# A change to a kernel

A Trainium2 kernel in raw Bass. Each change is traced through the code before it is run; then its result is given, and at the end why.

## The kernel

This version passes the check below. Parts that the changes do not touch are left out, as marked.

~~~python
import concourse.bass as bass
from concourse import mybir
from contextlib import ExitStack
F32 = mybir.dt.float32
F32R = mybir.dt.float32r
ALU = mybir.AluOpType
ACT = mybir.ActivationFunctionType
AX = mybir.AxisListType
def layer_program(nc, x, ctx_in, w1, b1, w2, b2, g1, beta1, g2, beta2, g3, beta3,
                  w_gate, w_up, w_down, out):
    P = 128
    B, S, D = x.shape
    SC = ctx_in.shape[1]
    DFF = w1.shape[1]
    FI = w_gate.shape[0]
    T = 2
    ROWS = T * P
    KC = D // P
    FC = DFF // P
    HALVES = S // ROWS
    PAIRS = B * HALVES
    BLK = 16
    FB = FI // BLK
    XB = D // BLK
    GH = FI // 2
    IC = -(-FI // P)
    IW = IC * P
    TAIL = FI - (IC - 1) * P
    UN = IC
    EPS = 1e-5
    SCALE = float(D) ** -0.5
    TOP = D * SCALE
    LIFT = 2.0 ** 22
    LIFT_MIN = 2.0 ** 22 + 1.0
    SIXTH = 1.0 / 6.0
    SIXTH_UP = SIXTH * (1.0 + 3.5 * 2.0 ** -24)
    SIXTH_DOWN = SIXTH - 2.0 ** -25
    SCALE_MIN = 1e-12
    es = ExitStack()
    with es:
        def sb(name, shape, dt=F32):
            return es.enter_context(nc.sbuf_tensor(name, shape, dt))
        def sem(name):
            return es.enter_context(nc.semaphore(name))
# ... lines 45 to 50 left out
        wd_hi = sb("wd_hi", [P, IC, D], F32R)
        wd_lo = sb("wd_lo", [P, IC, D], F32R)
# ... lines 53 to 55 left out
        def late(i):
            return w_raw[:, T * i:T * (i + 1), :]
        def late_d(i):
            return wd_flat[:, T * D * i:T * D * (i + 1)].rearrange("p (t d) -> p t d", t=T)
# ... lines 60 to 120 left out
        ha = sb("ha", [P, T, IW])
        hq = sb("hq", [P, T, IW])
        h_amax = sb("h_amax", [P, T, IW // BLK])
        h_div = sb("h_div", [P, T, IW // BLK])
        h_rec = sb("h_rec", [P, T, IW // BLK])
        h_neg = sb("h_neg", [P, T, IW // BLK])
        hqT_hi = sb("hqT_hi", [P, T, IW], F32R)
        hqT_lo = sb("hqT_lo", [P, T, IW], F32R)
        x2 = sb("x2", [P, T, D])
        w2_raw = ((hh[:].rearrange("p t w -> p (t w)").rearrange("p (f d) -> p f d", d=D), 0, T * IC // 2),
                  (xa[:], T * IC // 2, FC))
        st = [sb(f"st{i}", [P, T, 9]) for i in range(5)]
        mv = [sb(f"mv{i}", [P, T, 2]) for i in range(5)]
        rs = [sb(f"rs{i}", [P, T]) for i in range(5)]
        nm = [sb(f"nm{i}", [P, T]) for i in range(5)]
        R = es.enter_context(nc.psum_tensor("R", [P, 4 * 512], F32))
        h_abs = R[:, 0:FI]
        TR = [es.enter_context(nc.psum_tensor(f"TR{i}", [P, 512], F32)) for i in range(2)]
        O = [es.enter_context(nc.psum_tensor(f"O{i}", [P, 512], F32)) for i in range(2)]
        def bank(i):
            return R[:, 512 * i:512 * (i + 1)]
        g1_in, beta1_in, rows2_in, rows3_in, cols_in = (sem(n) for n in (
            "g1_in", "beta1_in", "rows2_in", "rows3_in", "cols_in"))
        cols_turned, cols_set = sem("cols_turned"), sem("cols_set")
        w1_in, w2_in, gate_in, up_in, wd_in = (sem(n) for n in ("w1_in", "w2_in", "gate_in", "up_in", "wd_in"))
        const_set = sem("const_set")
        waits_passed = sem("waits_passed")
        table_set, first_table = sem("table_set"), sem("first_table")
        ident_zeroed = sem("ident_zeroed")
        ident_set = sem("ident_set")
        shift2_set, shift_hi_set, shift_parts_set = sem("shift2_set"), sem("shift_hi_set"), sem("shift_parts_set")
        b1_turned, b1_fold_set = sem("b1_turned"), sem("b1_fold_set")
        ctx_vals_set = sem("ctx_vals_set")
        pad_set = sem("pad_set")
        w1_hi_set, w1_lo_set = sem("w1_hi_set"), sem("w1_lo_set")
        w2_hi_set, w2_lo_set = sem("w2_hi_set"), sem("w2_lo_set")
        wq_amax, wq_div, wq_rec, wq_neg = sem("wq_amax"), sem("wq_div"), sem("wq_rec"), sem("wq_neg")
        wq_scaled, wq_abs, wq_lifted, wq_grid = sem("wq_scaled"), sem("wq_abs"), sem("wq_lifted"), sem("wq_grid")
        wq_set, wq_tail, wq_turned = sem("wq_set"), sem("wq_tail"), sem("wq_turned")
        wq_hi, wq_lo = sem("wq_hi"), sem("wq_lo")
        xin_in = [sem(f"xin_in{i}") for i in range(2)]
        xres_in = [sem(f"xres_in{i}") for i in range(2)]
        ctx_rows_in = sem("ctx_rows_in")
        ln_stat = [sem(f"ln_stat{i}") for i in range(5)]
        ln_aggr = [sem(f"ln_aggr{i}") for i in range(5)]
        ln_eps = sem("ln_eps")
        ln_rstd = [sem(f"ln_rstd{i}") for i in range(5)]
        ln_shift = [sem(f"ln_shift{i}") for i in range(5)]
        ln_out = [sem(f"ln_out{i}") for i in range(5)]
        y0_turned, y0T_set = sem("y0_turned"), sem("y0T_set")
        scores_full, scores_diag = sem("scores_full"), sem("scores_diag")
        exp_full, exp_diag, masked = sem("exp_full"), sem("exp_diag"), sem("masked")
        pv_done = sem("pv_done")
        rsum1_set, z1_set = sem("rsum1_set"), sem("z1_set")
        y1_set = sem("y1_set")
        n1_turned, y1T_set = sem("n1_turned"), sem("y1T_set")
        ctx_turned, ctxT_set, ctx_hi_set, ctx_lo_set = sem("ctx_turned"), sem("ctxT_set"), sem("ctx_hi_set"), sem("ctx_lo_set")
        cross_scores, cmax_set, cexp_set = sem("cross_scores"), sem("cmax_set"), sem("cexp_set")
# ... lines 179 to 194 left out
        x2_out = [sem(f"x2_out{i}") for i in range(2)]
        x_v = x.rearrange("b (h t p) d -> b h p t d", h=HALVES, t=T)
        out_v = out.rearrange("b (h t p) d -> b h p t d", h=HALVES, t=T)
        A, F, Q = 1, 2, 3
        FF2_CUT = 5 * FC // 8
        FF2_TURN = FC // 4
        FIRST = 3
        HEAD = 3
        DIAG, FULL = 2, 3
        TURNED = 2 * 512
        def wait(eng, s, b, h, lag, k, j):
            mul, add = HALVES * k, k * (h - lag) + j
            if isinstance(b, int):
                if mul * b + add > 0:
                    eng.wait_ge(s, min(mul * b + add, k * PAIRS))
            else:
                assert FIRST * mul + add > 0
                eng.wait_ge(s, b * mul + add)
        def wait_alone(eng, s, b, h, lag, k, j):
            wait(eng, s, b, h, lag, k, j)
            eng.sem_inc(waits_passed, 1)
        def wait_batch(eng, s, b, k, j):
            if isinstance(b, int):
                if k * b + j > 0:
                    eng.wait_ge(s, min(k * b + j, k * B))
            else:
                assert FIRST * k + j > 0
                eng.wait_ge(s, b * k + j)
        def live(b, h, lag):
            return not isinstance(b, int) or 0 <= HALVES * b + h - lag < PAIRS
        def slots(eng, slot, start):
            for n in range(start, HALVES * FIRST):
                slot(n // HALVES, n % HALVES)
            with eng.Fori(FIRST, B - 1) as b:
                for h in range(HALVES):
                    slot(b, h)
            for n in range(PAIRS - HALVES, PAIRS + Q + 2):
                slot(n // HALVES, n % HALVES)
        def blocks(ap):
            return ap.rearrange("p (n k) -> p n k", k=BLK)
        def per_block(ap, n):
            return ap.unsqueeze(2).to_broadcast([P, n, BLK])
        NG = 2 * UN // 3 + KC
        def w_group(g):
            if g < 4:
                return w_raw[:, 3 * g:3 * g + 3, :].rearrange("p u d -> p (u d)"), 3 * D
            return wd_raw[:, g - 4, :], FI
        W_BASE = (0, 1024, 0, 1024, 1024, 0)
        def w_dest(g, hi):
            src = R[:, W_BASE[g]:W_BASE[g] + IW]
            if g < 4:
                m, u = g // 2, 3 * (g % 2)
                dst = (gu_hi if hi else gu_lo)[:, :, m, P * u:P * (u + 3)]
                return dst, src.rearrange("p (c r) -> p c r", c=KC)
            dst = (wd_hi if hi else wd_lo)[:, :, P * (g - 4):P * (g - 3)]
            return dst, src.rearrange("p (c r) -> p c r", c=IC)
        def w_upper(act, g):
            dst, src = w_dest(g, True)
            act.wait_ge(wq_turned, g + 1)
            act.activation(dst, src, ACT.Copy).then_inc(wq_hi, 1)
        block = es.enter_context(nc.Block())
        @block.sync
        def _(sp):
            def load_x(b, h, par):
                sp.dma_start(x_in[par][:], x_v[b, h]).then_inc(xin_in[par], 16)
            load_x(0, 0, 0)
            r = 0
            for v in (b1, g1, beta1, g2, beta2):
                n = v.shape[0] // P
                sp.dma_start(col_rows[r:r + n, :], v.rearrange("(c p) -> c p", p=P)).then_inc(cols_in, 16)
                r += n
            def load_ffn(w, m, w_in):
                UF = (UN - 1) * P
                sp.dma_start(w_raw[:, UN * m:UN * m + UN - 1, :],
                             w[0:UF, :].rearrange("(u p) d -> p u d", p=P)).then_inc(w_in, 16)
                sp.dma_start(w_raw[0:TAIL, UN * m + UN - 1, :], w[UF:FI, :]).then_inc(w_in, 16)
            def load_row(v, row, row_in):
                sp.dma_start(row[:], v.partition_broadcast(P)).then_inc(row_in, 16)
# ... lines 273 to 290 left out
            def slot(b, h):
                first = isinstance(b, int) and HALVES * b + h == 0
                nb, nh = (b, 1) if h == 0 else (b + 1, 0)
                if not isinstance(nb, int) or 2 < HALVES * nb + nh < PAIRS:
# ... lines 295 to 314 left out
        def _(pool):
# ... lines 316 to 325 left out
            def w_scaled(g):
                raw, width = w_group(g)
                n = width // BLK
                pool.wait_ge(wq_rec, g + 1)
                if g >= 2:
                    pool.wait_ge(wq_grid, g - 1)
                pool.tensor_tensor(blocks(hs[:, g % 2, 0:width]), blocks(raw),
                                   per_block(h_rec[:, g % 2, 0:n], n), ALU.mult).then_inc(wq_scaled, 1)
            def w_unscaled(g):
                width = w_group(g)[1]
                n, r = width // BLK, g % 2
                pool.wait_ge(wq_grid, g + 1)
                pool.wait_ge(wq_neg, g + 1)
                if g >= 2:
                    pool.wait_ge(wq_turned, g - 1)
                pool.tensor_tensor(blocks(hq[:, r, 0:width]), blocks(ha[:, r, 0:width]),
                                   per_block(h_neg[:, r, 0:n], n), ALU.mult).then_inc(wq_set, 1)
                if g >= NG - KC:
                    pool.memset(hq[:, r, FI:IW], 0.0).then_inc(wq_tail, 1)
            def shift2_row_set():
                pool.wait_ge(rows2_in, 16 * 3)
                pool.tensor_tensor(shift2_row[:], beta2_row[:], b2_row[:], ALU.add).then_inc(shift2_set, 1)
                pool.wait_ge(shift2_set, 1)
            def w2_lower():
                for i, (raw, f0, f1) in enumerate(w2_raw):
                    pool.wait_ge(w2_hi_set, i + 1)
                    pool.tensor_tensor(w2_lo[:, f0:f1, :], raw, w2_hi[:, f0:f1, :].bitcast(F32),
                                       ALU.subtract).then_inc(w2_lo_set, 1)
            def power(i, b, h, lag, ts):
                k = T // len(ts)
                t0 = ts[0]
                wait(pool, ln_aggr[i], b, h, lag, T, t0 + len(ts))
                pool.tensor_tensor(rs[i][:, t0:t0 + len(ts)], mv[i][:, t0:t0 + len(ts), 1],
                                   neg_half[:, 0:len(ts)], ALU.pow).then_inc(ln_rstd[i], 1)
            def scale_h(b, h, t):
                wait(pool, hq_rec, b, h, Q, T, t + 1)
                wait(pool, hq_grid, b, h, Q + 1, T, t + 1)
                pool.tensor_tensor(blocks(hs[:, t, 0:FI]), blocks(hh[:, t, 0:FI]),
                                   per_block(h_rec[:, t, 0:FB], FB), ALU.mult).then_inc(hq_scaled, 1)
            def unscale_h(b, h, t):
                wait(pool, hq_grid, b, h, Q, T, t + 1)
                wait(pool, hq_turned, b, h, Q + 1, T, t + 1)
                pool.tensor_tensor(blocks(hq[:, t, 0:FI]), blocks(ha[:, t, 0:FI]),
                                   per_block(h_div[:, t, 0:FB], FB), ALU.mult).then_inc(hq_set, 1)
            def gain_rows(b, h, lag, t, i, n, y, g_row, y_set):
                wait(pool, ln_out[i], b, h, lag, T, t + 1)
                pool.tensor_tensor(y, n[:, t, :], g_row[:], ALU.mult).then_inc(y_set, 1)
            def context_values(b):
                wait_batch(pool, ctx_rows_in, b, 32, 32)
                wait_batch(pool, ctx_lo_set, b, 1, 0)
                pool.tensor_tensor(ctx_vals[:], ctx_rows[:], beta1_row[:], ALU.add).then_inc(ctx_vals_set, 1)
            def masks(b, h):
                wait_alone(pool, exp_diag, b, h, 0, 1, 1)
                v = e_diag[:, P:3 * P].rearrange("p (i q) -> p i q", i=2)
                pool.affine_select(out=v, in_=v, compare_op=ALU.is_ge, fill=0.0, base=0,
                                   pattern=[[0, 2], [1, P]], channel_multiplier=-1).then_inc(masked, 1)
            def h_lower_last(b, h):
                wait(pool, h_hi_set, b, h, F, 4, 4)
                pool.tensor_tensor(hT_lo[:, 6:8, :], hT[:, 6:8, :], hT_hi[:, 6:8, :].bitcast(F32),
                                   ALU.subtract).then_inc(h_lo_last, 1)
            def residual(b, h):
                pool.wait_ge(xres_in[h], b * 16)
                wait(pool, x1_set, b, h, F + 1, T, T)
                for t in range(T):
                    pool.tensor_tensor(xb[:, t, :], x_res[h][:, t, :], beta3_row[:],
                                       ALU.add).then_inc(xb_set, 1)
            def y_rows(b, h, norm1, t):
                if norm1:
                    gain_rows(b, h, A, t, 1, z1, y1[:, t, :], g1_row, y1_set)
                else:
                    gain_rows(b, h, F, t, 2, z2, y2[t][:], g2_row, y2_set)
            def slot(b, h):
# ... lines 398 to 405 left out
                if f1:
                    power(4, b, g, F, (0,))
                    power(3, b, g, F, (1,))
                    if isinstance(b, int) and HALVES * b + h == Q:
                        w_unscaled(5)
                    scale_x(b, g, 0)
# ... lines 412 to 415 left out
                if f:
                    y_rows(b, h, False, 0)
                    y_rows(b, h, False, 1)
                if f1:
                    scale_x(b, g, 1)
# ... lines 421 to 425 left out
                if f:
                    residual(b, h)
                if live(b, h, 0) and h == 0:
                    context_values(b)
                if q:
                    scale_h(b, h, 0)
                if f:
                    h_lower_last(b, h)
                if a:
                    y_rows(b, h, True, 0)
                    y_rows(b, h, True, 1)
                if live(b, h + 1, 0):
                    power(0, b, h + 1, 0, (0, 1))
                if q:
                    unscale_h(b, h, 0)
                    scale_h(b, h, 1)
                if a:
                    power(2, b, h, A, (0, 1))
                if f:
                    power(3, b, h, F, (0,))
            def gamma3(b, h, t):
                wait(pool, ln_out[3], b, h, F, T, t + 1)
                pool.tensor_tensor(z3[:, t, :], z3[:, t, :], g3_row[:], ALU.mult).then_inc(y3_set, 1)
            def x1_sum(b, h, t):
                wait(pool, y3_set, b, h, F, T, t + 1)
                wait(pool, xb_set, b, h, F, T, t + 1)
                wait(pool, x2_set, b, h, Q + 1, T, t + 1)
                pool.tensor_tensor(x1[(h - F) % 2][:, t, :], z3[:, t, :], xb[:, t, :], ALU.add).then_inc(x1_set, 1)
            def scale_x(b, h, t):
                wait(pool, xq_rec, b, h, F, T, t + 1)
                pool.tensor_tensor(blocks(xs[:, t, :]), blocks(xn[:, t, :]),
                                   per_block(x_rec[:, t, :], XB), ALU.mult).then_inc(xq_scaled, 1)
            def unscale_x(b, h, t):
                wait(pool, xq_grid, b, h, F, T, t + 1)
                wait(pool, xq_turned, b, h, Q, T, t + 1)
                pool.tensor_tensor(blocks(xq[:, t, :]), blocks(xa[:, t, :]),
                                   per_block(x_div[:, t, :], XB), ALU.mult).then_inc(xq_set, 1)
            def head():
                power(0, 0, 0, 0, (0, 1))
# ... lines 465 to 472 left out
                pool.wait_ge(g1_in, 16)
                y_rows(0, 1, True, 0)
                y_rows(0, 1, True, 1)
                w_unscaled(1)
                w_scaled(2)
# ... lines 478 to 482 left out
                w_scaled(3)
                y_rows(1, 0, False, 0)
                power(1, 1, 0, A, (0, 1))
                y_rows(1, 0, False, 1)
# ... lines 487 to 504 left out
        def _(act):
# ... lines 506 to 508 left out
            act.wait_ge(cols_turned, 1)
            act.activation(cols[:], TR[0][:, 0:FC + 4 * KC], ACT.Copy).then_inc(cols_set, 1)
            act.wait_ge(cols_set, 1)
            def w_abs(g):
                width = w_group(g)[1]
                act.wait_ge(wq_scaled, g + 1)
                if g >= 2:
                    act.wait_ge(wq_set, g - 1)
                act.activation(ha[:, g % 2, 0:width], hs[:, g % 2, 0:width], ACT.Abs,
                               scale=LIFT).then_inc(wq_abs, 1)
            def w1_upper():
                act.wait_ge(w1_in, 16)
                for k in range(KC):
                    act.activation(w1_hi[:, k, :], w1_raw[:, k, :], ACT.Copy,
                                   scale=g2_col[:, k:k + 1]).then_inc(w1_hi_set, 1)
            def w2_upper(i):
                raw, f0, f1 = w2_raw[i]
                act.wait_ge(w2_in, 16 * 2)
                act.activation(w2_hi[:, f0:f1, :], raw, ACT.Copy).then_inc(w2_hi_set, 1)
            def shift2_upper():
                act.wait_ge(shift2_set, 1)
                for p in (0, 32):
                    act.activation(shift_parts[p:p + 1, :], shift2_row[p:p + 1, :],
                                   ACT.Copy).then_inc(shift_hi_set, 1)
            def norm(i, b, h, lag, t, k, src, dst):
                j = (t // (T // k)) + 1
                wait(act, ln_rstd[i], b, h, lag, k, j)
                wait(act, ln_shift[i], b, h, lag, k, j)
                act.activation(dst, src, ACT.Identity, bias=nm[i][:, t:t + 1],
                               scale=rs[i][:, t:t + 1]).then_inc(ln_out[i], 1)
            def xT_upper(b, h, t):
                wait(act, xq_turned, b, h, Q, T, t + 1)
                wait(act, up_done, b, h, Q + 1, 2 * T, 2 * t + 2)
                act.activation(xqT_hi[:, t, :], TR[0][:, 0:KC * P], ACT.Copy).then_inc(xqT_hi_set, 1)
            def silu(b, h, t, ss):
                for s in ss:
                    wait(act, gate_done, b, h, Q, 2 * T, 2 * t + s + 1)
                    wait(act, hq_scaled, b, h, Q + 1, T, t + 1)
                    act.activation(hh[:, t, GH * s:GH * (s + 1)], bank(2 * s)[:, 0:GH],
                                   ACT.Silu).then_inc(silu_set, 1)
            def abs_h(b, h, t):
                wait(act, hq_scaled, b, h, Q, T, t + 1)
                if t == 0:
                    wait(act, h_set, b, h, Q, 2 * T, 2 * T - 1)
                else:
                    wait(act, hq_grid, b, h, Q, T, 1)
                act.activation(h_abs, hs[:, t, 0:FI], ACT.Abs, scale=LIFT).then_inc(hq_abs, 1)
            def abs_x(b, h, t):
                wait(act, xq_scaled, b, h, F, T, t + 1)
                act.activation(xa[:, t, :], xs[:, t, :], ACT.Abs, scale=LIFT).then_inc(xq_abs, 1)
            def relu(b, h, js):
                for j in js:
                    wait(act, ff1_done, b, h, F, 4, j + 1)
                    for c in (2 * j, 2 * j + 1):
                        act.activation(hT[:, c, :], bank(j)[:, ROWS * (c % 2):ROWS * (c % 2 + 1)],
                                       ACT.Relu, bias=b1_fold[:, c:c + 1]).then_inc(relu_set, 1)
            def relu_upper(b, h, js):
                for j in js:
                    wait(act, relu_set, b, h, F, FC, 2 * j + 2)
                    act.activation(hT_hi[:, 2 * j:2 * j + 2, :], hT[:, 2 * j:2 * j + 2, :],
                                   ACT.Copy).then_inc(h_hi_set, 1)
            def hT_upper(b, h, t):
                wait(act, hq_turned, b, h, Q, T, t + 1)
                act.activation(hqT_hi[:, t, :], R[:, TURNED:TURNED + IW], ACT.Copy).then_inc(hqT_hi_set, 1)
            def warm(b, h, func, n):
                wait(act, table_set, b, h, Q, 2, n)
                act.activation(table_word[:], neg_half[:, 0:1], func).then_inc(table_set, 1)
            def norm_x(b, h):
                act.wait_ge(xin_in[h], b * 16 + 16)
                if h == 0:
                    wait(act, pv_done, b, h, A, T, T)
                for t in range(T):
                    norm(0, b, h, 0, t, 1, x_in[h][:, t, :], y0[:, T * h + t, 0:D])
            def affine_turned(b, h, lag, turned, yT, g_col, beta_col, done):
                wait(act, turned, b, h, lag, 1, 1)
                for c in range(KC):
                    act.activation(yT[:, c, :], TR[1][:, ROWS * c:ROWS * (c + 1)], ACT.Identity,
                                   bias=beta_col[:, c:c + 1], scale=g_col[:, c:c + 1]).then_inc(done, 1)
            def exp_scores(b, h):
                wait(act, scores_diag, b, h, 0, 1, 1)
                act.activation(e_diag[:, P:4 * P], bank(DIAG)[:, P:4 * P], ACT.Exp, bias=neg_top[:],
                               scale=SCALE).then_inc(exp_diag, 1)
            def exp_rest(b, h):
                if h == 1:
                    wait_batch(act, scores_full, b, 1, 1)
                    act.activation(e_full[:], bank(FULL), ACT.Exp, bias=neg_top[:], scale=SCALE).then_inc(exp_full, 1)
            def context(b):
                wait_batch(act, ctx_turned, b, 1, 1)
                act.activation(ctxT[:], TR[0][:, 0:KC * SC].rearrange("p (c s) -> p c s", c=KC),
                               ACT.Copy, scale=SCALE).then_inc(ctxT_set, 1)
                wait_batch(act, ctx_vals_set, b, 1, 1)
                act.activation(ctx_hi[:], ctx_vals[:], ACT.Copy, scale=2.0).then_inc(ctx_hi_set, 1)
            def exp_cross(b, h):
                wait(act, cmax_set, b, h, A, 1, 1)
                for t in range(T):
                    twice = TR[1][:, SC * t:SC * (t + 1)].unsqueeze(1).to_broadcast([P, 2, SC])
                    act.activation(ce[:, t, :, :], twice, ACT.Exp, bias=cmax_neg[:, t:t + 1],
                                   accum_out=csum[:, t:t + 1]).then_inc(cexp_set, 1)
            def copy_y0T(b, h):
                wait(act, y0_turned, b, h, 0, 1, 1)
                act.activation(y0T[:, :, ROWS * h:ROWS * (h + 1)],
                               TR[1][:].rearrange("p (c r) -> p c r", c=KC), ACT.Copy).then_inc(y0T_set, 1)
            def y2T_upper(b, h):
                wait(act, n2_turned, b, h, F, 1, 1)
                act.activation(y2T_hi[:], TR[1][:].rearrange("p (c r) -> p c r", c=KC),
                               ACT.Copy).then_inc(y2T_hi_set, 1)
            def cp_upper(b, h):
                wait(act, cp_turned, b, h, A, 1, 1)
                act.activation(cpT[:], TR[1][:, 0:ROWS], ACT.Copy).then_inc(cp_hi_set, 1)
            def slot(b, h):
                a, f, q = live(b, h, A), live(b, h, F), live(b, h, Q)
# ... lines 620 to 646 left out
                if q:
                    warm(b, h, ACT.Silu, 0)
                    if isinstance(b, int) and HALVES * b + h == Q:
                        w_upper(act, 5)
                    xT_upper(b, h, 0)
# ... lines 652 to 660 left out
                    xT_upper(b, h, 1)
                    silu(b, h, 0, (1,))
                if a:
                    norm(1, b, h, A, 0, 1, z1[:, 0, :], z1[:, 0, :])
                    norm(1, b, h, A, 1, 1, z1[:, 1, :], z1[:, 1, :])
                if f:
                    relu_upper(b, h, (3,))
                if q:
                    silu(b, h, 1, (0,))
                if a:
                    affine_turned(b, h, A, n1_turned, y1T, g1_col, beta1_col, y1T_set)
                if q:
                    silu(b, h, 1, (1,))
                    abs_h(b, h, 0)
                    warm(b, h, ACT.Exp, 1)
                if a:
                    exp_cross(b, h)
                    cp_upper(b, h)
                if q:
                    hT_upper(b, h, 0)
                if front and h == 0:
                    context(b)
                if q:
                    abs_h(b, h, 1)
                if a:
                    norm(2, b, h, A, 0, 1, z2[:, 0, :], z2[:, 0, :])
                    norm(2, b, h, A, 1, 1, z2[:, 1, :], z2[:, 1, :])
            def head():
                norm_x(0, 0)
                copy_y0T(0, 0)
                exp_scores(0, 0)
                w_abs(0)
                context(0)
                norm_x(0, 1)
                w_abs(1)
                copy_y0T(0, 1)
                w1_upper()
# ... lines 698 to 739 left out
        def _(pe):
            mm = nc.tensor.matmul
            def turn(o, i):
                return nc.tensor.transpose(o, i, ident[:])
# ... lines 744 to 747 left out
            def w_turn(g, relus, exps, fulls):
                pe.wait_ge(wq_set, g + 1)
                if g >= 4:
                    pe.wait_ge(wq_tail, g - 3)
                before = max((i + 1 for i in range(g) if W_BASE[i] == W_BASE[g]), default=0)
                if before > 0:
                    pe.wait_ge(wq_hi, before)
                    pe.wait_ge(wq_lo, before)
                for s, n in ((relu_set, relus), (exp_diag, exps), (exp_full, fulls)):
                    if n > 0:
# ... lines 758 to 766 left out
            def fold_b1(j):
                if j == 0:
                    pe.wait_ge(w1_in, 16)
                    pe.wait_ge(cols_set, 1)
                    pe.wait_ge(ctxT_set, 1)
                for f in (2 * j, 2 * j + 1):
                    for k in range(KC):
                        last = mm(TR[0][:, f:f + 1], w1_raw[:, k, P * f:P * (f + 1)], beta2_col[:, k:k + 1],
                                  start=(k == 0), stop=(k == KC - 1))
                if f == FC - 1:
                    last.then_inc(b1_turned, 1)
            def ready_for_ff1(b, h):
                n = HALVES * b + h if isinstance(b, int) else None
                if n == F:
                    pe.wait_ge(w1_hi_set, KC)
                    pe.wait_ge(w1_lo_set, KC)
                    pe.wait_ge(b1_fold_set, 1)
                    pe.wait_ge(wq_lo, 1)
                if n == F + 1:
                    pe.wait_ge(wq_lo, 3)
            def ready_for_scores(b, h):
                n = HALVES * b + h if isinstance(b, int) else None
                if n == 2:
                    pe.wait_ge(wq_lo, 2)
                if n == 3:
                    pe.wait_ge(wq_lo, 5)
            def ready_for_ff2(b, h):
                if isinstance(b, int) and HALVES * b + h == F:
                    for s, n in ((w2_hi_set, 2), (w2_lo_set, 2), (shift_parts_set, 1)):
                        pe.wait_ge(s, n)
            def ready_for_gate_up(b, h):
                if isinstance(b, int) and HALVES * b + h == Q:
                    pe.wait_ge(wq_hi, NG)
                    pe.wait_ge(wq_lo, NG)
            def turn_xq(b, h, t):
                wait(pe, xq_set, b, h, Q, T, t + 1)
                if h == 1 and t == 0:
                    wait_batch(pe, ctxT_set, b, 1, 1)
                for c in range(KC):
                    last = turn(TR[0][:, P * c:P * (c + 1)], xq[:, t, P * c:P * (c + 1)])
                last.then_inc(xq_turned, 1)
# ... lines 808 to 826 left out
            def turn_rows(b, h, lag, n, out_bank, done):
                for c in range(KC):
                    for t in range(T):
                        last = turn(out_bank[:, ROWS * c + P * t:ROWS * c + P * (t + 1)],
                                    n(t)[:, P * c:P * (c + 1)])
                last.then_inc(done, 1)
# ... lines 833 to 843 left out
            def scores_rest(b, h):
                q0 = ROWS * h
                if h == 1:
                    for key in range(T):
                        for c in range(KC):
                            last = mm(bank(FULL)[:, ROWS * key:ROWS * (key + 1)], y0T[:, c, P * key:P * (key + 1)],
                                      y0T[:, c, q0:q0 + ROWS], start=(c == 0), stop=(c == KC - 1))
                    last.then_inc(scores_full, 1)
            def values(b, h, t):
                half = 1 - h
                if t == 0:
# ... lines 855 to 857 left out
                    wait(pe, z2_set, b, h, F, T, T)
                else:
                    wait(pe, z3_set, b, h, F + 1, T, T)
                lhs = []
# ... lines 862 to 866 left out
                for i, (key, e) in enumerate(lhs):
                    last = mm(O[t][:, 0:D + 1], e, y0[:, key, :], start=(i == 0), stop=(i == len(lhs) - 1))
                last.then_inc(pv_done, 1)
            def ff1(b, h, fs):
# ... lines 871 to 876 left out
                    wait(pe, exp_diag, b, h, 0, 1, 1)
                    if h == 1:
                        wait_batch(pe, exp_full, b, 1, 1)
                for f in fs:
                    o = bank(f // 2)[:, ROWS * (f % 2):ROWS * (f % 2 + 1)]
                    cols = slice(P * f, P * (f + 1))
                    for c in range(KC):
                        mm(o, w1_hi[:, c, cols], y2T_hi[:, c, :], start=(c == 0), stop=False)
                        mm(o, w1_hi[:, c, cols], y2T_lo[:, c, :], start=False, stop=False)
                        last = mm(o, w1_lo[:, c, cols], y2T_hi[:, c, :], start=False, stop=(c == KC - 1))
                    if f % 2 == 1:
                        last.then_inc(ff1_done, 1)
            def turn_hq(b, h, t):
                wait(pe, hq_set, b, h, Q, T, t + 1)
                if t == 0:
                    wait(pe, h_set, b, h, Q, 2 * T, 2 * T)
                else:
                    wait(pe, hqT_lo_set, b, h, Q, T, 1)
                for i in range(IC):
                    last = turn(R[:, TURNED + P * i:TURNED + P * (i + 1)], hq[:, t, P * i:P * (i + 1)])
                last.then_inc(hq_turned, 1)
            def down(b, h, t):
                wait(pe, hqT_hi_set, b, h, Q, T, t + 1)
                wait(pe, hqT_lo_set, b, h, Q, T, t + 1)
                wait(pe, z1_set, b, h, A - 1, T, t + 1)
                o = O[t][:, 0:D]
                for i in range(IC):
                    hi, lo = hqT_hi[:, t, P * i:P * (i + 1)], hqT_lo[:, t, P * i:P * (i + 1)]
                    mm(o, hi, wd_hi[:, i, :], start=(i == 0), stop=False)
                    mm(o, hi, wd_lo[:, i, :], start=False, stop=False)
                    last = mm(o, lo, wd_hi[:, i, :], start=False, stop=(i == IC - 1))
                last.then_inc(down_done, 1)
            def ff2(b, h, t, fs):
                if t == 0:
                    n = fs[-1] // 2 + 1
                    wait(pe, h_hi_set, b, h, F, 4, n)
                    wait(pe, h_lo_set, b, h, F, 3, min(n, 3))
                    if n == 4:
                        wait(pe, h_lo_last, b, h, F, 1, 1)
                    if fs[0] == 0:
                        wait(pe, x2_set, b, h, Q + 1, T, T)
                else:
                    wait(pe, z3_set, b, h, F, T, 1)
                o = O[1][:, 0:D]
                if fs[0] == 0:
                    mm(o, ones[:], shift_parts[:], start=True, stop=False)
                for f in fs:
                    hi, lo = hT_hi[:, f, P * t:P * (t + 1)], hT_lo[:, f, P * t:P * (t + 1)]
                    mm(o, hi, w2_hi[:, f, :], start=False, stop=False)
                    mm(o, hi, w2_lo[:, f, :], start=False, stop=False)
                    last = mm(o, lo, w2_hi[:, f, :], start=False, stop=(f == FC - 1))
                if f == FC - 1:
                    last.then_inc(ff2_done, 1)
            def cross_values(b, h):
                wait(pe, cp_hi_set, b, h, A, 1, 1)
                wait(pe, cp_lo_set, b, h, A, 1, 1)
                if h == 1:
                    wait_batch(pe, ctx_hi_set, b, 1, 1)
                    wait_batch(pe, ctx_lo_set, b, 1, 1)
                wait(pe, x2_set, b, h, Q + 1, T, 1)
                for t in range(T):
                    o = O[0][:, D * t:D * (t + 1)]
                    mm(o, cpT[:, P * t:P * (t + 1)], ctx_hi[:], start=True, stop=False)
                    last = mm(o, cpT[:, P * t:P * (t + 1)], ctx_lo[:], start=False, stop=True)
                last.then_inc(cpv_done, 1)
            def cross(b, h):
                wait(pe, y1T_set, b, h, A, KC, KC)
                if h == 1:
                    wait_batch(pe, ctxT_set, b, 1, 1)
                for t in range(T):
                    for c in range(KC):
                        last = mm(TR[1][:, SC * t:SC * (t + 1)], y1T[:, c, P * t:P * (t + 1)], ctxT[:, c, :],
                                  start=(c == 0), stop=(c == KC - 1))
                last.then_inc(cross_scores, 1)
            def turn_context(b):
                wait_alone(pe, ctx_rows_in, b, 0, 0, 16, 32)
                for c in range(KC):
                    last = nc.tensor.transpose(TR[0][:, SC * c:SC * (c + 1)],
                                               ctx_rows[0:SC, P * c:P * (c + 1)], ident[0:SC, 0:SC])
                last.then_inc(ctx_turned, 1)
            def turn_y0(b, h):
                wait(pe, ln_out[0], b, h, 0, T, T)
                turn_rows(b, h, 0, lambda t: y0[:, T * h + t, :], TR[1], y0_turned)
            def turn_z1(b, h):
                wait(pe, ln_out[1], b, h, A, T, T)
                turn_rows(b, h, A, lambda t: z1[:, t, :], TR[1], n1_turned)
            def turn_z2(b, h):
                wait(pe, ln_out[2], b, h, F, T, T)
                turn_rows(b, h, F, lambda t: z2[:, t, :], TR[1], n2_turned)
            def turn_cross(b, h):
                wait(pe, cexp_set, b, h, A, T, T)
                for t in range(T):
                    last = turn(TR[1][:, P * t:P * (t + 1)], ce[:, t, :, :].rearrange("p a s -> p (a s)"))
                last.then_inc(cp_turned, 1)
# ... lines 971 to 1082 left out
        def _(dve):
            v = nc.vector
            def f32(ap):
                return ap.bitcast(F32)
            def w_find(g):
                raw, width = w_group(g)
                n, r = width // BLK, g % 2
                if g == 0:
                    dve.wait_ge(gate_in, 32)
# ... lines 1092 to 1094 left out
                if g == 4:
                    dve.wait_ge(wd_in, 16)
                v.tensor_reduce(h_amax[:, r, 0:n], blocks(raw), AX.X, ALU.max,
                                apply_absolute_value=True).then_inc(wq_amax, 1)
                dve.wait_ge(wq_amax, g + 1)
                if g >= 2:
                    dve.wait_ge(wq_scaled, g - 1)
                v.tensor_scalar(h_div[:, r, 0:n], h_amax[:, r, 0:n], SIXTH_UP, SCALE_MIN,
                                ALU.mult, ALU.max).then_inc(wq_div, 1)
                if g >= 2:
                    dve.wait_ge(wq_set, g - 1)
                v.tensor_scalar(h_neg[:, r, 0:n], h_amax[:, r, 0:n], -SIXTH_DOWN, -SCALE_MIN,
                                ALU.mult, ALU.min).then_inc(wq_neg, 1)
                dve.wait_ge(wq_div, g + 1)
                v.reciprocal(h_rec[:, r, 0:n], h_div[:, r, 0:n]).then_inc(wq_rec, 1)
            def w_lift(g):
                width, r = w_group(g)[1], g % 2
                dve.wait_ge(wq_abs, g + 1)
                v.scalar_tensor_tensor(hs[:, r, 0:width], ha[:, r, 0:width], LIFT_MIN, hs[:, r, 0:width],
                                       ALU.max, ALU.add).then_inc(wq_lifted, 1)
            def w_drop(g):
                width, r = w_group(g)[1], g % 2
                dve.wait_ge(wq_lifted, g + 1)
                v.scalar_tensor_tensor(ha[:, r, 0:width], ha[:, r, 0:width], LIFT_MIN, hs[:, r, 0:width],
                                       ALU.max, ALU.subtract).then_inc(wq_grid, 1)
            def w_lower(g):
                dst, src = w_dest(g, False)
                hi, _ = w_dest(g, True)
                dve.wait_ge(wq_turned, g + 1)
                dve.wait_ge(wq_hi, g + 1)
                v.tensor_tensor(dst, src, f32(hi), ALU.subtract).then_inc(wq_lo, 1)
            for i in range(5):
                v.memset(st[i][:, :, 6:8], 0.0).then_inc(ln_eps, 1)
                v.memset(st[i][:, :, 8:9], EPS * D).then_inc(ln_eps, 1)
            dve.wait_ge(ln_eps, 10)
            for m in range(2):
                v.memset(w_raw[TAIL:P, UN * (m + 1) - 1, :], 0.0).then_inc(pad_set, 1)
            def w1_lower():
                dve.wait_ge(w1_in, 16)
                dve.wait_ge(cols_set, 1)
                for k in range(KC):
                    dve.wait_ge(w1_hi_set, k + 1)
                    v.scalar_tensor_tensor(w1_lo[:, k, :], w1_raw[:, k, :], g2_col[:, k:k + 1],
                                           f32(w1_hi[:, k, :]), ALU.mult, ALU.subtract).then_inc(w1_lo_set, 1)
            def b1_folded():
                dve.wait_ge(b1_turned, 1)
                v.tensor_tensor(b1_fold[:], TR[0][:, 0:FC], b1_col, ALU.add).then_inc(b1_fold_set, 1)
            def shift2_lower():
                dve.wait_ge(shift_hi_set, 2)
                v.tensor_tensor(shift_parts[32:33, :], shift2_row[32:33, :], f32(shift_parts[32:33, :]),
                                ALU.subtract).then_inc(shift_parts_set, 1)
            def stats(i, b, h, lag, t, src):
                v.bn_stats(st[i][:, t, 0:6], src[:, t, :]).then_inc(ln_stat[i], 1)
            def aggregate(i, b, h, lag, t):
                wait_alone(dve, ln_stat[i], b, h, lag, T, t + 1)
                v.bn_aggr(mv[i][:, t, :], st[i][:, t, :]).then_inc(ln_aggr[i], 1)
            def shift(i, b, h, lag, ts):
                k, t0, n = T // len(ts), ts[0], len(ts)
                wait(dve, ln_rstd[i], b, h, lag, k, t0 // n + 1)
                v.scalar_tensor_tensor(nm[i][:, t0:t0 + n], mv[i][:, t0:t0 + n, 0], -1.0,
                                       rs[i][:, t0:t0 + n], ALU.mult, ALU.mult).then_inc(ln_shift[i], 1)
            def h_product(b, h, t, s):
                wait(dve, silu_set, b, h, Q, 2 * T, 2 * t + s + 1)
                wait(dve, up_done, b, h, Q, 2 * T, 2 * t + s + 1)
                v.tensor_tensor(hh[:, t, GH * s:GH * (s + 1)], hh[:, t, GH * s:GH * (s + 1)],
                                bank(2 * s + 1)[:, 0:GH], ALU.mult).then_inc(h_set, 1)
            def block_max(t, n, src, amax, s_amax):
                v.tensor_reduce(amax[:, t, 0:n], blocks(src), AX.X, ALU.max,
                                apply_absolute_value=True).then_inc(s_amax, 1)
            def block_scale(b, h, lag, t, n, amax, div, s_amax, s_div):
                wait(dve, s_amax, b, h, lag, T, t + 1)
                v.tensor_scalar(div[:, t, 0:n], amax[:, t, 0:n], SIXTH_UP, SCALE_MIN,
                                ALU.mult, ALU.max).then_inc(s_div, 1)
            def h_max(b, h, t):
                wait(dve, h_set, b, h, Q, 2 * T, 2 * t + 2)
                wait(dve, hq_set, b, h, Q + 1, T, t + 1)
                block_max(t, FB, hh[:, t, 0:FI], h_amax, hq_amax)
            def h_scale(b, h, t):
                wait(dve, hq_set, b, h, Q + 1, T, t + 1)
                block_scale(b, h, Q, t, FB, h_amax, h_div, hq_amax, hq_div)
            def h_reciprocal(b, h, t):
                wait(dve, hq_div, b, h, Q, T, t + 1)
                v.reciprocal(h_rec[:, t, 0:FB], h_div[:, t, 0:FB]).then_inc(hq_rec, 1)
            def x_max(b, h, t):
                wait(dve, ln_out[4], b, h, F, T, t + 1)
                block_max(t, XB, xn[:, t, :], x_amax, xq_amax)
            def x_scale(b, h, t):
                wait(dve, xq_set, b, h, Q, T, t + 1)
                block_scale(b, h, F, t, XB, x_amax, x_div, xq_amax, xq_div)
            def x_reciprocal(b, h, t):
                wait(dve, xq_div, b, h, F, T, t + 1)
                v.reciprocal(x_rec[:, t, :], x_div[:, t, :]).then_inc(xq_rec, 1)
            def h_lift(b, h, t):
                wait(dve, hq_abs, b, h, Q, T, t + 1)
                v.scalar_tensor_tensor(hs[:, t, 0:FI], h_abs, LIFT_MIN, hs[:, t, 0:FI],
                                       ALU.max, ALU.add).then_inc(hq_lifted, 1)
            def h_drop(b, h, t):
                wait(dve, hq_lifted, b, h, Q, T, t + 1)
                wait(dve, hq_set, b, h, Q + 1, T, t + 1)
                v.scalar_tensor_tensor(ha[:, t, 0:FI], h_abs, LIFT_MIN, hs[:, t, 0:FI],
                                       ALU.max, ALU.subtract, reverse1=True).then_inc(hq_grid, 1)
            def x_lift(b, h, t):
                wait(dve, xq_abs, b, h, F, T, t + 1)
                v.scalar_tensor_tensor(xs[:, t, :], xa[:, t, :], LIFT_MIN, xs[:, t, :],
                                       ALU.max, ALU.add).then_inc(xq_lifted, 1)
            def x_drop(b, h, t):
                wait(dve, xq_lifted, b, h, F, T, t + 1)
                v.scalar_tensor_tensor(xa[:, t, :], xa[:, t, :], LIFT_MIN, xs[:, t, :],
                                       ALU.max, ALU.subtract, reverse1=True).then_inc(xq_grid, 1)
            def xT_lower(b, h, t):
                wait(dve, xqT_hi_set, b, h, Q, T, t + 1)
                v.tensor_tensor(xqT_lo[:, t, :], TR[0][:, 0:KC * P], f32(xqT_hi[:, t, :]),
                                ALU.subtract).then_inc(xqT_lo_set, 1)
            def h_lower(b, h, js):
                for j in js:
                    wait(dve, h_hi_set, b, h, F, 4, j + 1)
                    v.tensor_tensor(hT_lo[:, 2 * j:2 * j + 2, :], hT[:, 2 * j:2 * j + 2, :],
                                    f32(hT_hi[:, 2 * j:2 * j + 2, :]), ALU.subtract).then_inc(h_lo_set, 1)
            def hT_lower(b, h, t):
                wait(dve, hqT_hi_set, b, h, Q, T, t + 1)
                v.tensor_tensor(hqT_lo[:, t, :], R[:, TURNED:TURNED + IW], f32(hqT_hi[:, t, :]),
                                ALU.subtract).then_inc(hqT_lo_set, 1)
            def down_add(b, h, t):
                wait(dve, down_done, b, h, Q, T, t + 1)
                store_wait(b, h, t)
                v.tensor_tensor(x2[:, t, :], O[t][:, 0:D], x1[(h - Q) % 2][:, t, :], ALU.add).then_inc(x2_set, 1)
            def store_wait(b, h, t):
                wait(dve, x2_out[t], b, h, Q + 1, 16, 16)
            def ff_sum(b, h, t):
                wait(dve, ff2_done, b, h, F, T, t + 1)
                wait(dve, y2_set, b, h, F, T, t + 1)
                wait(dve, x1_set, b, h, F + 1, T, t + 1)
                v.tensor_tensor(z3[:, t, :], O[1][:, 0:D], y2[t][:], ALU.add).then_inc(z3_set, 1)
            def x1_stats(b, h, t):
                wait(dve, x1_set, b, h, F, T, t + 1)
                stats(4, b, h, F, t, x1[(h - F) % 2])
            def z3_stats(b, h, t):
                wait(dve, z3_set, b, h, F, T, t + 1)
                stats(3, b, h, F, t, z3)
            def x_norm(b, h, t):
                wait(dve, ln_rstd[4], b, h, F, T, t + 1)
                i = (h - F) % 2
                v.tensor_scalar(xn[:, t, :], x1[i][:, t, :], mv[4][:, t, 0:1], rs[4][:, t:t + 1],
                                ALU.subtract, ALU.mult).then_inc(ln_out[4], 1)
            def cross_sum(b, h):
                wait(dve, cpv_done, b, h, A, 1, 1)
                wait(dve, crec_set, b, h, A, 1, 1)
                wait(dve, y1_set, b, h, A, T, T)
                wait(dve, y2_set, b, h, F, T, T)
                for t in range(T):
                    v.scalar_tensor_tensor(z2[:, t, :], O[0][:, D * t:D * (t + 1)], crec[:, t:t + 1],
                                           y1[:, t, :], ALU.mult, ALU.add).then_inc(z2_set, 1)
            def y2T_lower(b, h):
                wait(dve, y2T_hi_set, b, h, F, 1, 1)
                v.tensor_tensor(y2T_lo[:], TR[1][:].rearrange("p (c r) -> p c r", c=KC), f32(y2T_hi[:]),
                                ALU.subtract).then_inc(y2T_lo_set, 1)
            def self_reciprocal(b, h, t):
                wait(dve, pv_done, b, h, A, T, t + 1)
                v.reciprocal(rsum1[:, t:t + 1], O[t][:, D:D + 1]).then_inc(rsum1_set, 1)
            def self_sum(b, h, t):
                half = 1 - h
                wait(dve, rsum1_set, b, h, A, T, t + 1)
                v.scalar_tensor_tensor(z1[:, t, :], O[t][:, 0:D], rsum1[:, t:t + 1],
                                       y0[:, T * half + t, 0:D], ALU.mult, ALU.add).then_inc(z1_set, 1)
            def cross_max(b, h):
                wait(dve, cross_scores, b, h, A, 1, 1)
                v.tensor_reduce(cmax_neg[:], TR[1][:, 0:T * SC].rearrange("p (t s) -> p t s", t=T), AX.X,
                                ALU.max, negate=True).then_inc(cmax_set, 1)
            def cross_reciprocal(b, h):
                wait(dve, cexp_set, b, h, A, T, T)
                v.reciprocal(crec[:], csum[:]).then_inc(crec_set, 1)
            def cp_lower(b, h):
                wait(dve, cp_hi_set, b, h, A, 1, 1)
                v.tensor_tensor(cpT[SC:P, :], TR[1][SC:P, 0:ROWS], f32(cpT[SC:P, :]),
                                ALU.subtract).then_inc(cp_lo_set, 1)
            def ctx_lower(b):
                wait_batch(dve, ctx_hi_set, b, 1, 1)
                v.scalar_tensor_tensor(ctx_lo[:], ctx_vals[:], 2.0, f32(ctx_hi[:]),
                                       ALU.mult, ALU.subtract).then_inc(ctx_lo_set, 1)
            def x_stats(b, h):
                par = h % 2
                dve.wait_ge(xin_in[par], (b + h // 2) * 16 + 16)
                wait(dve, ln_out[0], b, h, 1, T, T)
                for t in range(T):
                    stats(0, b, h, 0, t, x_in[par])
# ... lines 1280 to 1399 left out
            def self_part(b, h, t):
                self_reciprocal(b, h, t)
                self_sum(b, h, t)
            def first_stats(b, h):
                x_stats(b, h)
                aggregate(0, b, h, 0, 0)
                aggregate(0, b, h, 0, 1)
            def self_stats(b, h):
                wait(dve, z1_set, b, h, A, T, T)
                stats(1, b, h, A, 0, z1)
                stats(1, b, h, A, 1, z1)
                aggregate(1, b, h, A, 0)
                aggregate(1, b, h, A, 1)
            def cross_stats(b, h):
                wait(dve, z2_set, b, h, A, T, T)
                stats(2, b, h, A, 0, z2)
                stats(2, b, h, A, 1, z2)
                aggregate(2, b, h, A, 0)
                aggregate(2, b, h, A, 1)
# ... lines 1419 to 1481 left out
_INS = ["x", "ctx_1024", "L0_xattn_w1", "L0_xattn_b1", "L0_xattn_w2", "L0_xattn_b2", "L0_xattn_g1",
        "L0_xattn_beta1", "L0_xattn_g2", "L0_xattn_beta2", "L0_xattn_g3", "L0_xattn_beta3",
        "L0_ffn_w_gate", "L0_ffn_w_up", "L0_ffn_w_down"]
def kernel(**inputs):
# ... lines 1486 to 1491 left out
    for name in _INS:
        a = _np.ascontiguousarray(inputs[name])
        arrays[f"in_{name}"] = a
        args.append(nc.dram_tensor(f"in_{name}", a.shape, _mybir.dt.from_np(a.dtype), kind="ExternalInput").ap())
    out = nc.dram_tensor("out", arrays["in_x"].shape, _mybir.dt.float32, kind="ExternalOutput").ap()
# ... lines 1497 to 1500 left out
~~~

## The check

Each version is built for the chip and then run in the instruction-level simulator with its race detector on. The run must end, and the outputs must be finite and agree with the reference within bounds. A version can fail by a data race, a semaphore race, a deadlock, NaN or inf, wrong values, a read of memory that it has not written, or a refusal by the build. The simulator fills memory that was never written with NaN and refuses most reads of bytes that still belong to an earlier tile.

## Change 1, to the kernel above

~~~diff
--- before.py
+++ after.py
@@ -157,6 +157,7 @@
         wq_amax, wq_div, wq_rec, wq_neg = sem("wq_amax"), sem("wq_div"), sem("wq_rec"), sem("wq_neg")
         wq_scaled, wq_abs, wq_lifted, wq_grid = sem("wq_scaled"), sem("wq_abs"), sem("wq_lifted"), sem("wq_grid")
         wq_set, wq_tail, wq_turned = sem("wq_set"), sem("wq_tail"), sem("wq_turned")
+        wd_tail_set, wd_stacked, wd_zero, hq_tail = (sem(s) for s in ("wd_tail_set", "wd_stacked", "wd_zero", "hq_tail"))
         wq_hi, wq_lo = sem("wq_hi"), sem("wq_lo")
         xin_in = [sem(f"xin_in{i}") for i in range(2)]
         xres_in = [sem(f"xres_in{i}") for i in range(2)]
@@ -251,6 +252,9 @@
         def w_upper(act, g):
             dst, src = w_dest(g, True)
             act.wait_ge(wq_turned, g + 1)
+            if g >= 4:
+                act.activation(wd_lo[0:TAIL, IC - 1, P * (g - 4):P * (g - 3)], src[0:TAIL, IC - 1, :],
+                               ACT.Copy).then_inc(wd_tail_set, 1)
             act.activation(dst, src, ACT.Copy).then_inc(wq_hi, 1)
         block = es.enter_context(nc.Block())
         @block.sync
@@ -341,7 +345,9 @@
                 pool.tensor_tensor(blocks(hq[:, r, 0:width]), blocks(ha[:, r, 0:width]),
                                    per_block(h_neg[:, r, 0:n], n), ALU.mult).then_inc(wq_set, 1)
                 if g >= NG - KC:
-                    pool.memset(hq[:, r, FI:IW], 0.0).then_inc(wq_tail, 1)
+                    pool.tensor_tensor(blocks(hq[:, r, FI:IW]), blocks(ha[:, r, FI - TAIL:FI]),
+                                       per_block(h_neg[:, r, FB - TAIL // BLK:FB], TAIL // BLK),
+                                       ALU.mult).then_inc(wq_tail, 1)
             def shift2_row_set():
                 pool.wait_ge(rows2_in, 16 * 3)
                 pool.tensor_tensor(shift2_row[:], beta2_row[:], b2_row[:], ALU.add).then_inc(shift2_set, 1)
@@ -367,6 +373,9 @@
                 wait(pool, hq_turned, b, h, Q + 1, T, t + 1)
                 pool.tensor_tensor(blocks(hq[:, t, 0:FI]), blocks(ha[:, t, 0:FI]),
                                    per_block(h_div[:, t, 0:FB], FB), ALU.mult).then_inc(hq_set, 1)
+                pool.tensor_tensor(blocks(hq[:, t, FI:IW]), blocks(ha[:, t, FI - TAIL:FI]),
+                                   per_block(h_div[:, t, FB - TAIL // BLK:FB], TAIL // BLK),
+                                   ALU.mult).then_inc(hq_tail, 1)
             def gain_rows(b, h, lag, t, i, n, y, g_row, y_set):
                 wait(pool, ln_out[i], b, h, lag, T, t + 1)
                 pool.tensor_tensor(y, n[:, t, :], g_row[:], ALU.mult).then_inc(y_set, 1)
@@ -892,6 +901,7 @@
                     wait(pe, h_set, b, h, Q, 2 * T, 2 * T)
                 else:
                     wait(pe, hqT_lo_set, b, h, Q, T, 1)
+                wait(pe, hq_tail, b, h, Q, T, t + 1)
                 for i in range(IC):
                     last = turn(R[:, TURNED + P * i:TURNED + P * (i + 1)], hq[:, t, P * i:P * (i + 1)])
                 last.then_inc(hq_turned, 1)
@@ -899,12 +909,18 @@
                 wait(pe, hqT_hi_set, b, h, Q, T, t + 1)
                 wait(pe, hqT_lo_set, b, h, Q, T, t + 1)
                 wait(pe, z1_set, b, h, A - 1, T, t + 1)
+                if isinstance(b, int) and HALVES * b + h == Q:
+                    pe.wait_ge(wd_tail_set, KC)
+                    pe.wait_ge(wd_stacked, KC)
+                    pe.wait_ge(wd_zero, 1)
                 o = O[t][:, 0:D]
-                for i in range(IC):
+                for i in range(IC - 1):
                     hi, lo = hqT_hi[:, t, P * i:P * (i + 1)], hqT_lo[:, t, P * i:P * (i + 1)]
                     mm(o, hi, wd_hi[:, i, :], start=(i == 0), stop=False)
                     mm(o, hi, wd_lo[:, i, :], start=False, stop=False)
-                    last = mm(o, lo, wd_hi[:, i, :], start=False, stop=(i == IC - 1))
+                    mm(o, lo, wd_hi[:, i, :], start=False, stop=False)
+                mm(o, hqT_hi[:, t, P * (IC - 1):IW], wd_hi[:, IC - 1, :], start=False, stop=False)
+                last = mm(o, hqT_lo[:, t, P * (IC - 1):IW], wd_lo[:, IC - 1, :], start=False, stop=True)
                 last.then_inc(down_done, 1)
             def ff2(b, h, t, fs):
                 if t == 0:
@@ -1122,7 +1138,15 @@
                 hi, _ = w_dest(g, True)
                 dve.wait_ge(wq_turned, g + 1)
                 dve.wait_ge(wq_hi, g + 1)
-                v.tensor_tensor(dst, src, f32(hi), ALU.subtract).then_inc(wq_lo, 1)
+                if g < 4:
+                    v.tensor_tensor(dst, src, f32(hi), ALU.subtract).then_inc(wq_lo, 1)
+                else:
+                    k = IC - 1
+                    v.tensor_tensor(hi[TAIL:P, k, :], src[TAIL:P, k, :], f32(hi[TAIL:P, k, :]),
+                                    ALU.subtract).then_inc(wd_stacked, 1)
+                    v.tensor_tensor(dst[:, 0:k, :], src[:, 0:k, :], f32(hi[:, 0:k, :]),
+                                    ALU.subtract).then_inc(wq_lo, 1)
+            v.memset(f32(wd_lo[TAIL:P, IC - 1, :]), 0.0).then_inc(wd_zero, 1)
             for i in range(5):
                 v.memset(st[i][:, :, 6:8], 0.0).then_inc(ln_eps, 1)
                 v.memset(st[i][:, :, 8:9], EPS * D).then_inc(ln_eps, 1)
~~~

### Trace

1. The hunks, in order.
- Four new semaphores: `wd_tail_set`, `wd_stacked`, `wd_zero`, `hq_tail`.
- `w_upper`, g >= 4: an extra ScalarE copy from `R` into `wd_lo[0:TAIL, IC-1, ...]`, +1 on `wd_tail_set`, placed before the `wq_hi` copy.
- `w_unscaled`: the memset of `hq[:, r, FI:IW]` becomes a Pool product of `ha[:, r, FI-TAIL:FI]` and `h_neg`, still +1 on `wq_tail`.
- `unscale_h`: a second Pool product of `ha` and `h_div` into `hq[:, t, FI:IW]`, +1 on `hq_tail`.
- `turn_hq`: waits on `hq_tail`.
- `down`: waits on three new semaphores at pair Q; the last chunk uses two matmuls instead of three.
- `w_lower`, g >= 4: an in-place write to `wd_hi[TAIL:P, k]` (`wd_stacked`), then `wd_lo[:, 0:k]` (`wq_lo`).
- A DVE memset of `wd_lo[TAIL:P, IC-1, :]` through an F32 view, +1 on `wd_zero`.

2. Sizes. `w_group` has 4 gate/up groups and `W_BASE` has 6 entries, so NG = 6. Four groups of 3 units give 2·UN = 12, UN = IC = 6, KC = 6 − 4 = 2, D = 256, IW = 768. The new products write IW − FI columns from TAIL columns, and IW − FI = 128 − TAIL. They match only for TAIL = 64, FI = 704. FI is an input shape and is not printed. FI = 704 gives FB = 44 and GH = 352, which fits a bank, and `FB - TAIL // BLK:FB` = 40:44, four blocks for 64 columns. For another FI between 641 and 768 the shapes would disagree at build.

3. Arithmetic of the last chunk, TAIL = 64. `hq[:, t, 640:768]` holds the tail twice, so after the transpose partitions 0..63 and 64..127 carry the same values; likewise for the weights. `wd_hi[0:64,5]` = w_hi, `wd_hi[64:128,5]` = src − hi = w_lo, `wd_lo[0:64,5]` = w_hi, `wd_lo[64:128,5]` = 0. First matmul: h_hi·w_hi + h_hi·w_lo. Second: h_lo·w_hi + h_lo·0. These are the three terms of the old loop. `start=(i == 0)` still opens the group. The duplicate uses the same `ha` columns 640:704 and the same scales 40:44 as the main product. Values agree.

4. Operand legality. Both SBUF operands of the `wd_stacked` instruction start at partition 64, with one PSUM input. The Pool products touch SBUF only. The ScalarE copy starts at partition 0 and writes float32r as its neighbour does. The memset writes a float32r tensor through `f32(...)`, and a float32r matmul later reads those bytes. Whether the build accepts a producer typed F32 for that operand, the Trainium skill does not say; this stays open as a build risk.

5. `wd_lo` writers. ScalarE writes partitions 0:64 of chunk 5, the memset 64:128 of chunk 5, DVE chunks 0:5: disjoint and together complete. PE reads them first in `down` at HALVES·b + h = 3, after `wd_tail_set >= 2`, `wd_stacked >= 2`, `wd_zero >= 1`; `wq_lo >= 6` was passed in `ready_for_gate_up`. Each counter has one producing engine and is waited at its full count. Whether `wd_lo` aliases a raw buffer is decided by its `sb` line, which shows a tensor of its own.

6. `w_lower` against ScalarE. The in-place write to `hi[TAIL:P, k]` follows `dve.wait_ge(wq_hi, g + 1)`, so the copy into `wd_hi` has ended. The second DVE instruction reads `hi[:, 0:k]`, chunks 0..4, not chunk 5: no read of what the first wrote. Is the extra ScalarE read of `R` finished when DVE reads that bank, or when PE overwrites it? It is queued before the `wq_hi` copy on the same engine; the Trainium skill (PSUM — Partial Sum Buffer) calls that queue strict FIFO. Both are reads by one engine, and the `wq_hi` increment comes after. The same ordering puts the `wd_stacked` read of `R` before `wq_lo`. This rests on in-order queues rather than on a semaphore of its own.

7. `w_unscaled`, g = 4, 5. The writer of `hq[:, r, FI:IW]` is still covered by `pe.wait_ge(wq_tail, g - 3)`: 1 and 2. New here are reads of `ha` and `h_neg` after the `wq_set` increment. No g = 6, 7 exists, so `w_abs` and `w_find` never overwrite them later. The next writer of `ha[:, r]` is `h_drop` of pair 0, far behind PE's `wq_tail` wait through `w_turn`, `wq_lo`, gate/up and `h_set`. Closed. `h_neg` is not written in the slots.

8. `unscale_h`, write side. `hq[:, t, FI:IW]` is written after `wait(pool, hq_turned, b, h, Q + 1, T, t + 1)`, the previous pair's transposes. For pair 0 (b=1, h=1, t=0) the value is 4·1 + 2·(1−4) + 1 = −1, no wait, as for the main product; the weight transposes of `hq` are ordered before through `hq_grid`, which descends from gate/up and `wq_lo >= 6`. `turn_hq` waits `hq_tail` at 4b + 2(h−3) + t + 1: 1 for pair 0, t=0; 2 for t=1; 2·PAIRS at the end, one increment per call. No deadlock, provided every `unscale_h(.., 1)` call precedes its `turn_hq` as `hq_set` already demands.

9. `unscale_h`, read side. The second product reads `ha[:, t, 640:704]` and `h_div[:, t, 40:44]` after the instruction that increments `hq_set`. The next pair's writers are `h_scale` (`h_div`) and `h_drop` (`ha`), and both wait `wait(dve, hq_set, b, h, Q + 1, T, t + 1)`, which covers only the first product. The Trainium skill (GPSIMD Engine Reference) says completion gates only waiters of that instruction's semaphore. So does another chain carry `hq_tail` to DVE? PE waits `hq_tail` in `turn_hq(p, t)` and increments `hq_turned`; ScalarE `hT_upper` follows; DVE `hT_lower(p, t)` waits `hqT_hi_set`.
- t = 0: the ScalarE slot runs `hT_upper(b, h, 0)` in the same slot, before the next slot's `silu`, and `h_product` of pair p+1 waits `silu_set`. `h_max`, `h_scale`, `h_drop` follow it on DVE. Closed by printed lines.
- t = 1: `abs_h(b, h, 1)` is near the end of the slot, so `unscale_h(p, 1)`, `turn_hq(p, 1)` and `hT_upper(p, 1)` fall in the next slot, in left-out lines. `turn_hq` writes `R[:, 1024:1792]`, banks 2 and 3, which gate/up of pair p+1 with s = 1 also write. `silu(b, h, 0, (1,))` reads bank 2, and `h_max(p+1, 1)` needs `h_set` at 2t + 2 = 4, all four products. `turn_hq(p+1, 0)` waits that same count and comes after `turn_hq(p, 1)` on PE. The passing use of banks 2, 3 needs `turn_hq(p, 1)` somewhere before it; its exact place against gate/up of p+1, t = 1 is in the unprinted PE slot. The printed ScalarE lines from `silu(b, h, 1, (0,))` onward contain no `hT_upper(.., 1)`, so it lies earlier in the slot than those, and `h_product(p+1, 1, 0)` waits on that `silu`. This closes t = 1 as well.

10. Weighing. Arithmetic, counts and first reads close. The riskiest new access is the late read of `ha` and `h_div` in `unscale_h`, closed by `wait(pe, hq_tail, ...)` carried through `hT_upper` and `silu_set`. Left open are the F32-typed memset feeding a float32r matmul, FI being 704, and the queue-order argument of step 6. None is shown to fail, so the forecast is a pass, with a build refusal the likeliest alternative.

Verdict before the run: it passes the check (chance of passing: 66 in 100).

### Result

The version passed the check. It also gave the right result on a Trainium2 chip.

## Why change 1 passed

A near version failed with a data race:

~~~text
RaceCondition: Serialization hazard (Pool instruction with Q7 core 4 writing SBUF partitions 64-79 then Pool instruction with Q7 core 0 writing SBUF partitions 64-79): the earlier instruction is Pool instruction #79 and engine Pool is only synchronized with Pool instructions through #73 when the current instruction issues; two Q7 cores both reading, or both writing, the same 16 SBUF partitions at the same time can corrupt data and hang the Pool engine (seen on trn2 hardware). Make the Pool engine wait for the earlier instruction's completion before it issues the current one.
Earlier instruction:
[cut]
~~~

From that version to this one (the hunks that bear on the fault; 4 others are left out):

~~~diff
--- before.py
+++ after.py
@@ -450,7 +453,4 @@
                 if f:
                     power(3, b, h, F, (0,))
-                if isinstance(b, int) and HALVES * b + h == Q:
-                    pool.wait_ge(wd_tail_set, 1)
-                    pool.memset(wd_lo[TAIL:P, IC - 1, :].bitcast(F32), 0.0).then_inc(wd_tail_set, 1)
             def gamma3(b, h, t):
                 wait(pool, ln_out[3], b, h, F, T, t + 1)
@@ -919,5 +911,7 @@
                 wait(pe, z1_set, b, h, A - 1, T, t + 1)
                 if isinstance(b, int) and HALVES * b + h == Q:
-                    pe.wait_ge(wd_tail_set, 3)
+                    pe.wait_ge(wd_tail_set, KC)
+                    pe.wait_ge(wd_stacked, KC)
+                    pe.wait_ge(wd_zero, 1)
                 o = O[t][:, 0:D]
                 for i in range(IC - 1):
@@ -1145,5 +1139,13 @@
                 dve.wait_ge(wq_turned, g + 1)
                 dve.wait_ge(wq_hi, g + 1)
-                v.tensor_tensor(dst, src, f32(hi), ALU.subtract).then_inc(wq_lo, 1)
+                if g < 4:
+                    v.tensor_tensor(dst, src, f32(hi), ALU.subtract).then_inc(wq_lo, 1)
+                else:
+                    k = IC - 1
+                    v.tensor_tensor(hi[TAIL:P, k, :], src[TAIL:P, k, :], f32(hi[TAIL:P, k, :]),
+                                    ALU.subtract).then_inc(wd_stacked, 1)
+                    v.tensor_tensor(dst[:, 0:k, :], src[:, 0:k, :], f32(hi[:, 0:k, :]),
+                                    ALU.subtract).then_inc(wq_lo, 1)
+            v.memset(f32(wd_lo[TAIL:P, IC - 1, :]), 0.0).then_inc(wd_zero, 1)
             for i in range(5):
                 v.memset(st[i][:, :, 6:8], 0.0).then_inc(ln_eps, 1)
~~~

The tail stacking needs `wd_lo[TAIL:P, IC - 1, :]` zeroed, a write that starts at partition 64 (TAIL = 64). The choice of engine for that write was the weak place. The deciding rule comes from the message: two Q7 cores must not write the same 16 partitions at once. A Pool instruction counts its cores from the operand's start partition.

The near version issued `pool.memset(wd_lo[TAIL:P, IC - 1, :].bitcast(F32), 0.0)`, so core 0 wrote partitions 64-79. An earlier Pool instruction starting at partition 0 has core 4 there. The message cuts its text; #79 is likely `power(3, b, h, F, (0,))`, printed just before. The one wait printed before it, `pool.wait_ge(wd_tail_set, 1)`, has its producer in hunks left out; by the message it left Pool synchronized with itself only through #73. The two writes need not share bytes.

This version issues `v.memset(f32(wd_lo[TAIL:P, IC - 1, :]), 0.0).then_inc(wd_zero, 1)` on VectorE, and `down` waits with `pe.wait_ge(wd_zero, 1)`. The new Pool products into `hq[:, r, FI:IW]` and `hq[:, t, FI:IW]` start at partition 0, like every printed Pool instruction, so each core keeps its own partitions. Values hold because the two tail matmuls give hi·hi + hi·lo + lo·hi, the three old terms.

The trace in hindsight. Steps 3, 5, 8 and 9 decided it: three terms kept, full-count waits before `down`, and `hq_tail` carried through `hT_upper` and `silu_set`. Step 4 checked the Pool products for memory only and never for start partition, the risk the near version exposes.

The result settles the F32-typed memset (built and right on the chip) and TAIL = 64, FI = 704, which step 2 inferred. The race detector accepted step 6's queue-order argument; one right chip run does not prove that order. Step 5 (call of `ready_for_gate_up`), step 7 (`w_turn`) and step 9 for t = 1 (place of `hT_upper(.., 1)`) rested on left-out lines.

To carry over. When a change adds a write to a partition range that does not start at 0, check which engine issues it. On Pool, check that it waits for the completion of the earlier Pool instructions that write those partitions from another start partition, even in other tensors.
